# A change to a kernel

A Trainium2 kernel in raw Bass for eight cores. Each change is traced through the code before it is run; then its result is given, and at the end why.

## The inputs

From the reference program:

~~~python
kernel_name = 'mk_decoder_postln_d1_seqx_r8_95b9ea'
~~~

The reference program's inputs, by name, type and shape, before any split over the cores:

~~~text
x: float32 [16, 56, 256]
ctx_2048: float32 [16, 1500, 256]
mask_BxS2_ik0: int32 [16, 1500]
L0_attn_Wq: float32 [256, 256]
L0_attn_bq: float32 [256]
L0_attn_Wk: float32 [256, 128]
L0_attn_bk: float32 [128]
L0_attn_Wv: float32 [256, 128]
L0_attn_bv: float32 [128]
L0_attn_Wo: float32 [256, 256]
L0_attn_bo: float32 [256]
L0_attn_Wr: float32 [256, 16]
L0_attn_br: float32 [16]
L0_xattn_Wq: float32 [256, 256]
L0_xattn_bq: float32 [256]
L0_xattn_Wk: float32 [256, 256]
L0_xattn_bk: float32 [256]
L0_xattn_Wv: float32 [256, 256]
L0_xattn_bv: float32 [256]
L0_xattn_Wo: float32 [256, 256]
L0_xattn_bo: float32 [256]
L0_xattn_ln_gamma: float32 [256]
L0_xattn_ln_beta: float32 [256]
L0_xattn_residual_scale: float32 []
L0_ffn_weight_up: float32 [1024, 256]
L0_ffn_weight_down: float32 [256, 1024]
L0_ffn_norm_weight: float32 [256]
L0_ffn_gamma: float32 [256]
~~~

## The kernel

This version passes the check below. Parts that the changes do not touch are left out, as marked.

~~~python
from contextlib import ExitStack
import numpy as np
import concourse.bass as bass
from concourse import mybir
F32 = mybir.dt.float32
F32R = mybir.dt.float32r
BF16 = mybir.dt.bfloat16
I32 = mybir.dt.int32
ALU = mybir.AluOpType
ACT = mybir.ActivationFunctionType
AX = mybir.AxisListType
CORES = 8
BATCH, SEQ, D = 16, 56, 256
B = BATCH // CORES
CTX = 1500
NH, HD = 16, 16
NKV = 8
HID = 1024
SLOT = 64
KD = D // 128
HB = HID // 128
HG = 4
HN = HID // HG
CT = 125
NT = CTX // CT
NCH = 3
CH = CTX // NCH
TPC = NT // NCH
CHUNKS = B * NCH
PIECES = 2 + TPC
PAIR = 2 * SEQ
HQ = 4 * SEQ
CYCLES = B * NT // 2
RING = 4
PR = 4
CR = 3
CS = 4
WP = 4
HC = CH // 2
BEFORE = 18
LATE = (1, 1, 2, 2, 1, 1, 2, 2, 1, 1, 2, 2)
DOWN_MAGNITUDES = (0, 1, 1, 2)
FIRST_LATE = 3
LOWS = {4: 2, 5: 6}
SUMS_AT = 3
TERNARY_AT = (4, 5, 5, 6, 6, 9, 9, 10)
FINISH_AT = (7, 8)
LATE_ROWS_AT = 3
GAIN_AT = 8
WARM_FIRST, WARM_LOAD, WARM_OUT, WARM_NORM = 14, 6, 3, 23
SCALE = float(HD) ** -0.5
CLIP = 50.0
EXP_MAX = float(np.exp(np.float64(CLIP)))
EXP_MIN = float(np.exp(np.float64(-CLIP)))
NEG = -1e30
MAGIC = 1.5 * 2.0 ** 23
QB = 127.0
R_BV1, R_BO1 = 384, 512
R_BO2, R_LNG, R_LNB, R_NW, R_FG, R_LATE = 0, 256, 512, 768, 1024, 1280
K_ID, K_DH, K_COS, K_SIN = 0, 128, 144, 160
C_BQ2, C_BK2, C_BV2, C_BR, C_RS = 176, 178, 180, 182, 183
C_HALF, C_BQ2H = 184, 186
K_ALL = 188
F_QK, F_ALL = KD * 128, KD * 512
H_ALL = KD * D + KD * HC
def spread(ap, axis, n):
    ap = ap.unsqueeze(axis)
    shape = list(ap.shape)
    shape[axis] = n
    return ap.to_broadcast(shape)
def build(nc, x, first, consts, values_0, ctx_0b, w_k, w_v1, ctx_in, mask, w_o, w_q2, w_o2, w_up, w_down,
          rows_early, rows_late, out):
    with ExitStack() as ctx:
        def sb(name, shape, dt=F32):
            return ctx.enter_context(nc.sbuf_tensor(name, shape, dt))
        def sem(name):
            return ctx.enter_context(nc.semaphore(name))
        SC = ctx.enter_context(nc.psum_tensor("SC", [128, 3, 2, 512], F32))
        A = [ctx.enter_context(nc.psum_tensor(f"A{i}", [128, 512], F32)) for i in range(2)]
        W = [SC[:, 2, i, :] for i in range(2)]
        ring = [W[0], W[1], A[0], A[1]]
        S = [SC[:, i // 2, i % 2, :] for i in range(4)]
        S4 = SC[:, 0:2, :, :].rearrange("p s a n -> p (s a) n")
        consts_sb = sb("consts_sb", [128, KD * 32 + K_ALL])
        w1r = consts_sb[:, 0:KD * 32].rearrange("p (k n) -> p k n", k=KD)
        kc = consts_sb[:, KD * 32:KD * 32 + K_ALL]
        ident = kc[:, K_ID:K_ID + 128]
        d2 = kc[:, C_HALF:C_HALF + 2]
        dh = kc[0:SLOT, K_DH:K_DH + 16]
        rl = sb("rl", [128, R_LATE])
        sgam, lng_rs = (rl[:, r:r + D] for r in (R_FG, R_LNG))
        ones = sb("ones", [128, 128])
# ... lines 93 to 107 left out
        nbr = sb("nbr", [128, 1])
# ... lines 109 to 117 left out
        chi = sb("chi", [128, CS, 2, KD, HC], F32R)
        clo = sb("clo", [128, CS, 2, KD, HC], F32R)
        kst = [sb(f"kst{b}", [128, KD, CTX]) for b in range(B)]
        v2 = [sb(f"v2_{b}", [128, NT, NH // 2, 4, HD]) for b in range(B)]
        with ExitStack() as lent:
            def early(name, shape, dt=F32):
                return lent.enter_context(nc.sbuf_tensor(name, shape, dt))
            first_sb = early("first_sb", [128, F_ALL])
            half0 = early("half0", [128, H_ALL])
            half1 = early("half1", [128, KD, HC])
            wk_raw = early("wk_raw", [128, KD * D])
            wv1 = early("wv1", [128, KD, 128])
            brow = early("brow", [1, R_BO1])
            wo = early("wo", [128, KD, D])
            wq2 = early("wq2", [128, KD, D])
# ... lines 133 to 142 left out
            pT = early("pT", [128, NKV, 128])
            oT = rcos[:, 0:D].rearrange("p (k n) -> p k n", k=KD)
            x1T = qkr[:, 0:D].rearrange("p (k n) -> p k n", k=KD)
            er = early("er", [SLOT, SLOT])
            sg = [early(f"sg{i}", [SLOT, SEQ + 4]) for i in range(3)]
            m8 = early("m8", [SLOT, 8])
            negm = early("negm", [SLOT, SEQ], BF16)
# ... lines 150 to 160 left out
        xTt = first_sb[:, 0:F_QK].rearrange("p (k n) -> p k n", k=KD)
        w1 = first_sb[:, F_QK:F_ALL].rearrange("p (k n) -> p k n", k=KD)
        wv_raw = half0[:, 0:KD * D]
        c0_raw = [half0[:, KD * D:H_ALL].rearrange("p (k n) -> p k n", k=KD), half1[:, :, :]]
# ... lines 165 to 167 left out
        P = [sb(f"P{i}", [CT, NH * SEQ]) for i in range(PR)]
# ... lines 169 to 186 left out
        first_in = sem("first_in")
        consts_in = sem("consts_in")
        brow_in = sem("brow_in")
        wv1_in = sem("wv1_in")
        wk_in = sem("wk_in")
        re_in = sem("re_in")
        x_in = sem("x_in")
# ... lines 194 to 203 left out
        set_ones = sem("set_ones")
# ... lines 205 to 220 left out
        qk_ready = sem("qk_ready")
        route_ready = sem("route_ready")
        v1_ready = sem("v1_ready")
# ... lines 224 to 226 left out
        er_ready = sem("er_ready")
        sig_steps = sem("sig_steps")
        negm_ready = sem("negm_ready")
        sel_ready = sem("sel_ready")
        vbd_ready = [sem(f"vbd_ready{j}") for j in range(2)]
        qT_ready = sem("qT_ready")
        kT_ready = sem("kT_ready")
        qT_copied = sem("qT_copied")
# ... lines 235 to 238 left out
        s1_sub = sem("s1_sub")
# ... lines 240 to 261 left out
        chi0_ready = [sem(f"chi0_ready{h}") for h in range(2)]
        chi_ready = sem("chi_ready")
        chi_late_ready = sem("chi_late_ready")
        clo0_ready = [sem(f"clo0_ready{h}") for h in range(2)]
# ... lines 266 to 296 left out
        VALUES = range(2, PIECES)
        ORDER = [(n, r) for n in range(CHUNKS) for r in ((*VALUES, 0, 1) if n < 2 else (0, 1, *VALUES))]
        RINGS = [i % RING if i < BEFORE else i % 2 for i in range(len(ORDER))]
        def between(c):
            return BEFORE + sum(LATE[:c]), BEFORE + sum(LATE[:c + 1])
        def chunk_in(n):
            return c_in[(n - 1) % CR], 16 * ((n - 1) // CR) + 16
        def high_made(n):
            return (chi_ready, n) if n < FIRST_LATE else (chi_late_ready, n - FIRST_LATE + 1)
        def raw(n):
            return craw[:, (n - 1) % CR, :, :, :]
        def bank_of(i):
            return ring[RINGS[i]]
        def last_piece(ring_bank, end):
            return max((j for j in range(end) if RINGS[j] == ring_bank), default=None)
        def k_count(i):
            return sum(r < 2 for _, r in ORDER[:i + 1])
        def v_count(i):
            return sum(r >= 2 for _, r in ORDER[:i + 1])
        def hT_group(part, g):
            n = HB // HG
            return hT[part][:, n * g:n * g + n, :].rearrange("p k n -> p (k n)")
        def steps_at(c, cycles):
            return [step for step, cycle in enumerate(cycles) if cycle == c]
        def ternary_part(i, part):
            n = KD * HID // WP
            return (up_raw, down_raw)[i], slice(n * part, n * part + n)
        def at(n, r):
            return ORDER.index((n, r))
        def chunk_end(n):
            return max(at(n, r) for r in range(PIECES)) + 1
        block = ctx.enter_context(nc.Block())
        @block.sync
        def _(sp):
            def chunk(n):
                if n > CR:
                    sp.wait_ge(clo_ready, n - CR)
                sp.dma_start(raw(n), ctx_in[n - 1, :, :, :, :]).then_inc(c_in[(n - 1) % CR], 16)
            sp.dma_start(first_sb[:, :], first).then_inc(first_in, 16)
            sp.dma_start(consts_sb[:, :], consts).then_inc(consts_in, 16)
            sp.dma_start(half0[:, :], values_0).then_inc(half_in[0], 16)
            sp.dma_start(half1[:, :, :], ctx_0b).then_inc(half_in[1], 16)
            sp.dma_start(wk_raw[:, :], w_k).then_inc(wk_in, 16)
            chunk(1)
            sp.dma_start(wv1[:, :, :], w_v1).then_inc(wv1_in, 16)
            chunk(2)
            sp.dma_start(wo[:, :, :], w_o).then_inc(wo_in, 16)
            sp.dma_start(xt[:, :], x).then_inc(x_in, 16)
            sp.dma_start(re[:, :], rows_early[R_BO1:R_BO1 + D].partition_broadcast(128)).then_inc(re_in, 16)
            chunk(3)
            sp.dma_start(wq2[:, :, :], w_q2).then_inc(wq2_in, 16)
            sp.dma_start(mski[:, :], mask).then_inc(mask_in, 16)
            sp.dma_start(up_raw[:, :], w_up).then_inc(up_in, 16)
            sp.dma_start(down_raw[:, :], w_down).then_inc(down_in, 16)
            chunk(4)
            sp.dma_start(rl[:, :], rows_late.partition_broadcast(128)).then_inc(rl_in, 16)
            sp.dma_start(wo2[:, :, :], w_o2).then_inc(wo2_in, 16)
            chunk(5)
            sp.wait_ge(y3_ready, 1)
            sp.dma_start(out[0, :, :], y3[0:SEQ, :]).then_inc(y_out, 16)
            sp.wait_ge(y_out, 16 * B)
        @block.tensor
        def _(te):
            def queries_keys():
                te.wait_ge(first_in, 16)
                for k in range(KD):
                    te.matmul(S[2][:, 0:384], xTt[:, k, :], w1[:, k, :], start=k == 0, stop=False)
                te.wait_ge(set_ones, 1)
                te.wait_ge(brow_in, 16)
                te.matmul(S[2][:, 0:384], ones[0:1, :], brow[0:1, 0:384], start=False, stop=True).then_inc(qk_ready, 1)
            def route():
                te.wait_ge(consts_in, 16)
                for b in range(B):
                    for k in range(KD):
                        mm = te.matmul(S[3][32 * b:32 * b + 32, 0:SLOT], w1r[:, k, :],
                                       xTt[:, k, SLOT * b:SLOT * b + SLOT], start=k == 0, stop=k == KD - 1)
                mm.then_inc(route_ready, 1)
            def turn_queries_keys():
                te.wait_ge(roped, 1)
                for j in range(2):
                    mm = te.transpose(S[0][:, 128 * j:128 * j + 128], qkr[:, 128 * j:128 * j + 128], ident)
                mm.then_inc(qT_ready, 1)
                te.transpose(S[1][:, 0:128], qkr[:, 256:384], ident).then_inc(kT_ready, 1)
            def self_scores():
                te.wait_ge(qT_copied, 1)
                te.wait_ge(kbd_ready, 1)
                te.wait_ge(er_ready, 1)
                for j in range(2):
                    for b in range(B):
                        for rg in range(4):
                            rows_g = slice(32 * rg, 32 * rg + 32)
                            mm = te.matmul(S[rg][SLOT * b:SLOT * b + SLOT, PAIR * j:PAIR * j + PAIR],
                                           qT[rows_g, j, SLOT * b:SLOT * b + SLOT], kbd[rows_g, b, :, :],
                                           start=j == 0, stop=False)
                mm.then_inc(s1_dots, 1)
            def masks():
                te.wait_ge(s1_dots, 1)
                te.wait_ge(sel_ready, 1)
                te.wait_ge(negm_ready, 1)
                for j in range(2):
                    for rg in range(4):
                        for e in range(2):
                            for b in range(B):
                                rows_b = slice(32 * b, 32 * b + 32)
                                c = PAIR * j + SEQ * e
                                mm = te.matmul(S[rg][SLOT * b:SLOT * b + SLOT, c:c + SEQ],
                                               sel[rows_b, 4 * rg + 2 * j + e, :], negm[rows_b, :],
                                               start=False, stop=j == e == 1)
                mm.then_inc(s1_ready, 1)
            def self_values():
                te.wait_ge(wv1_in, 16)
                te.wait_ge(s1_sub, 2)
                for b in range(B):
                    for k in range(KD + 1):
                        for j in range(2):
                            o = S[3 - j][SLOT * j:SLOT * j + SLOT, 128 * b:128 * b + 128]
                            if k < KD:
                                te.matmul(o, xTt[:, k, SLOT * b:SLOT * b + SLOT], wv1[:, k, :], start=k == 0, stop=False)
                            else:
                                mm = te.matmul(o, ones[0:1, 0:SLOT], brow[0:1, R_BV1:R_BO1], start=False, stop=True)
                mm.then_inc(v1_ready, 1)
            def turn_exponentials():
                te.wait_ge(p1_exp, 2)
                for g in range(NKV):
                    mm = te.transpose(S[g // 4][:, 128 * (g % 4):128 * (g % 4) + 128],
                                      pe[:, 128 * g:128 * g + 128], ident)
                    if g % 4 == 3:
                        mm.then_inc(pT_ready, 1)
            def self_products():
                for j in range(2):
                    te.wait_ge(vbd_ready[j], 1)
                te.wait_ge(pTa_copied, 1)
                te.wait_ge(pTb_copied, 1)
                for g in range(NKV):
                    for b in range(B):
                        c = 128 * (g // 4) + SLOT * b
                        mm = te.matmul(S[0][32 * (g % 4):32 * (g % 4) + 32, c:c + SLOT], vbd[:, b, g, :],
                                       pT[:, g, SLOT * b:SLOT * b + SLOT], start=True, stop=True)
                mm.then_inc(oT_ready, 1)
            def turn_reciprocals():
                te.wait_ge(p1_wide, 1)
                for h in range(2):
                    mm = te.matmul(S[2][:, 128 * h:128 * h + 128], st_wide[:, 128 * h:128 * h + 128], ident, start=True, stop=True)
                mm.then_inc(recT_ready, 1)
            def self_project():
                te.wait_ge(wo_in, 16)
                te.wait_ge(oT_copied, 1)
                for k in range(KD):
                    mm = te.matmul(S[1][:, 0:D], oT[:, k, :], wo[:, k, :], start=k == 0, stop=k == KD - 1)
                mm.then_inc(o1_ready, 1)
            def turn_rows():
                te.wait_ge(y1_normed, 1)
                for j in range(KD):
                    mm = te.transpose(S[2][:, 128 * j:128 * j + 128], x1[:, 128 * j:128 * j + 128], ident)
                mm.then_inc(x1T_ready, 1)
            def cross_queries():
                te.wait_ge(wq2_in, 16)
                te.wait_ge(x1T_copied, 1)
                for j in range(KD):
                    for k in range(KD):
                        mm = te.matmul(S[3 - 3 * j][:, 0:128], wq2[:, k, 128 * j:128 * j + 128],
                                       x1T[:, k, :], start=k == 0, stop=k == KD - 1)
                    mm.then_inc(q2_ready, 1)
            products = ((0, 0), (1, 0), (0, 1))
            def bank_free(ring_bank, end=len(ORDER)):
                before = last_piece(ring_bank, end)
                if before is not None:
                    if ORDER[before][1] < 2:
                        te.wait_ge(k_ready, k_count(before))
                    else:
                        te.wait_ge(v_ready, v_count(before))
# ... lines 468 to 501 left out
            def parts(first, last, steps):
                for s in steps:
                    for i in range(first, last):
                        product(i, s)
            def pieces(first, last):
                for i in range(first, last):
                    parts(i, i + 1, range(3))
            def scores(c):
                b, i = divmod(2 * c, NT)
                if i % TPC == 0:
                    te.wait_ge(k_ready, max(k_count(at(b * NCH + i // TPC, r)) for r in range(2)))
                if c == 0:
                    for k in range(KD):
                        te.wait_ge(qbd_ready[k], 2)
                else:
                    te.wait_ge(p2_exp, 2 * c)
                for h in range(2):
                    for r in range(KD):
                        for rg in range(4):
                            rows_g = slice(32 * rg, 32 * rg + 32)
                            n = HQ * h + PAIR * r
                            mm = te.matmul(S[rg][0:CT, n:n + PAIR], kst[b][rows_g, r, CT * (i + h):CT * (i + h) + CT],
                                           qbd[rows_g, b, r, :, :], start=h == r == 0, stop=h == r == 1)
                mm.then_inc(s2_ready, 1)
# ... lines 526 to 547 left out
            def out_bias():
                te.wait_ge(rl_in, 16)
                te.wait_ge(wo2_in, 16)
                te.wait_ge(num_steps, 2)
                te.matmul(A[0][:, 0:D], ones[0:1, :], rl[0:1, R_BO2:R_BO2 + D], start=True, stop=False)
                for k in range(KD):
                    te.matmul(A[0][:, 0:D], spread(kc[:, C_BV2 + k], 1, 128), wo2[:, k, :], start=False, stop=False)
            def out_project():
                te.wait_ge(num_steps, 3)
                for k in range(KD):
                    te.wait_ge(o2_ready, k + 1)
                    mm = te.matmul(A[0][:, 0:D], o2T[:, k, :], wo2[:, k, :], start=False, stop=k == KD - 1)
                mm.then_inc(d3_ready, 1)
            def keep_warm(bank, n):
                for _ in range(n):
                    te.matmul(bank[:, 0:512], warm_w[:, :], spread(warm_w[:, :], 1, 4), start=True, stop=True)
            te.wait_ge(set_warm, 1)
            keep_warm(S[0], WARM_FIRST)
            queries_keys()
            route()
            keep_warm(S[0], WARM_LOAD)
            parts(0, 2, (0,))
            turn_queries_keys()
            parts(2, 4, (0,))
            parts(0, 4, (1,))
            self_scores()
            parts(0, 2, (2,))
            parts(4, 6, (0,))
            parts(2, 4, (2,))
            masks()
            parts(4, 6, (1, 2))
            parts(6, 8, range(3))
            self_values()
            turn_exponentials()
            parts(8, 10, range(2))
            self_products()
            turn_reciprocals()
            parts(8, 10, (2,))
            pieces(10, 11)
            self_project()
            pieces(11, 14)
            turn_rows()
            pieces(14, 16)
            cross_queries()
            pieces(16, BEFORE)
            for c in range(CYCLES):
                scores(c)
                if c > 0:
# ... lines 596 to 598 left out
                if c == SUMS_AT:
                    bank_free(3)
                    te.wait_ge(w_abs, 2 * WP)
                    te.matmul(A[1][:, 0:2 * WP], ones[:, :], wsum[:, :, :].rearrange("p i w -> p (i w)"),
                              start=True, stop=True).then_inc(w_sums, 1)
            weigh(B * NT - 2)
            weigh(B * NT - 1)
# ... lines 606 to 619 left out
            def turn(g):
                te.wait_ge(h_ready, g + 1)
                for k in range(HN // 128):
                    mm = te.transpose(turned[g][:, 128 * k:128 * k + 128], th[:, HN * g + 128 * k:HN * g + 128 * k + 128],
                                      ident)
                mm.then_inc(hT_ready, 1)
            def down(g, part):
                te.wait_ge((hThi_ready, hTlo_ready)[part], g + 1)
                for k in range(HB // HG * g, HB // HG * (g + 1)):
                    mm = te.matmul(W[1][:, 0:D], hT[part][:, k, :], wdn[:, k, :],
                                   start=part == 0 and k == 0, stop=part == 1 and k == HB - 1)
                return mm
# ... lines 632 to 641 left out
        def _(se):
            def split_weights(i):
                hi, r = ((wv[0], wv_raw), (wk[0], wk_raw[:, :]))[i]
                se.wait_ge((half_in[0], wk_in)[i], 16)
                se.copy(hi[:, :, :].rearrange("p k n -> p (k n)"), r).then_inc(whi_ready, 1)
            def self_values(j):
                rows_j = slice(SLOT * j, SLOT * j + SLOT)
                se.wait_ge(set_zero, 4)
                se.wait_ge(v1_ready, 1)
                se.copy(vbd[rows_j, :, :, HD * j:HD * j + HD].rearrange("p b g d -> p (b g) d"),
                        S[3 - j][rows_j, 0:D].rearrange("p (h d) -> p h d", d=HD)).then_inc(vbd_ready[j], 1)
            def take_piece(i):
                n, r = ORDER[i]
                b, c = divmod(n, NCH)
                bank = bank_of(i)
                se.wait_ge(piece_ready, i + 1)
                if r < 2:
                    se.activation(kst[b][:, r, CH * c:CH * c + CH], bank[:, 0:CH], ACT.Identity,
                                  bias=kc[:, C_BK2 + r:C_BK2 + r + 1]).then_inc(k_ready, 1)
                else:
                    se.copy(v2[b][0:CT, TPC * c + r - 2, :, 0:4:3, :],
                            bank[0:CT, 0:D].rearrange("p (g e d) -> p g e d", e=2, d=HD)).then_inc(v_ready, 1)
            def take_pieces(first, last):
                for i in range(first, last):
                    take_piece(i)
            def split_high(n):
                arrived, count = chunk_in(n)
                se.wait_ge(arrived, count)
                se.copy(chi[:, n % CS, :, :, :], raw(n)).then_inc(chi_ready, 1)
            def magnitudes(part):
                n = KD * HID // WP
                cols = slice(n * part, n * part + n)
                se.wait_ge(up_in, 16)
                se.activation(wup[:, :, :].rearrange("p k n -> p (k n)")[:, cols], up_raw[:, cols], ACT.Abs,
                              accum_out=wsum[:, 0, part:part + 1]).then_inc(w_abs, 1)
            def self_exponentials(j):
                se.wait_ge(s1_sub, j + 1)
                se.activation(pe4[:, :, j, :], pe4[:, :, j, :], ACT.Exp, scale=SCALE).then_inc(p1_exp, 1)
            def exponentials(t):
                se.wait_ge(s2_ready, t // 2 + 1)
                if t >= PR:
                    se.wait_ge(pv_done, t - PR + 1)
                n = HQ * (t % 2)
                o = P[t % PR][:, :].rearrange("p (g n) -> p g n", g=4)
                for g in (slice(0, 2), slice(2, 4)) if t == B * NT - 1 else (slice(0, 4),):
                    se.activation(o[:, g, :], S4[0:CT, g, n:n + HQ], ACT.Exp, bias=mbias[:, t:t + 1],
                                  scale=mscale[:, t:t + 1]).then_inc(p2_exp, 1)
            se.dma_start(brow[:, :], rows_early[0:R_BO1].partition_broadcast(1)).then_inc(brow_in, 16)
            se.wait_ge(set_ones, 2)
            se.activation(table[:, :], neg_half[:, :], ACT.Exp)
            se.wait_ge(set_cols, 1)
            se.wait_ge(route_ready, 1)
            se.activation(er[:, :], S[3][0:SLOT, 0:SLOT], ACT.Exp, bias=nbr[0:SLOT, :], scale=-1.0).then_inc(er_ready, 1)
            split_weights(0)
            se.wait_ge(half_in[1], 16)
            se.copy(chi[:, 0, 1, :, :], c0_raw[1]).then_inc(chi0_ready[1], 1)
            se.wait_ge(qT_ready, 1)
            se.copy(qT[:, :, :].rearrange("p j n -> p (j n)"), S[0][:, 0:256]).then_inc(qT_copied, 1)
            split_weights(1)
            split_high(1)
            take_pieces(0, 4)
            split_high(2)
            self_exponentials(0)
            take_pieces(4, 5)
            self_exponentials(1)
            take_pieces(5, 6)
            self_values(1)
            for h, copied in enumerate((pTa_copied, pTb_copied)):
                se.wait_ge(pT_ready, h + 1)
                se.copy(pT[:, 4 * h:4 * h + 4, :].rearrange("p g n -> p (g n)"), S[h]).then_inc(copied, 1)
            take_pieces(6, 8)
            se.wait_ge(recT_ready, 1)
            se.copy(recT[:, :], S[2][:, 0:D]).then_inc(recT_copied, 1)
            take_pieces(8, 10)
            take_pieces(10, 11)
            for part in range(2):
                magnitudes(part)
            take_pieces(11, 13)
            magnitudes(2)
            take_pieces(13, 14)
            se.wait_ge(x1T_ready, 1)
            se.copy(x1T[:, :, :].rearrange("p j n -> p (j n)"), S[2][:, 0:256]).then_inc(x1T_copied, 1)
            magnitudes(3)
            take_pieces(14, 16)
            src = S[0][:, 0:128].rearrange("p (b q) -> p b q", b=B)[:, :, 0:SEQ]
            se.wait_ge(q2_ready, 2)
            for e in range(2):
                se.activation(qbd[:, :, 1, e, :], src, ACT.Identity, bias=kc[:, C_BQ2H + e:C_BQ2H + e + 1],
                              scale=kc[:, C_HALF + e:C_HALF + e + 1]).then_inc(qbd_ready[1], 1)
            take_pieces(16, BEFORE)
            se.wait_ge(set_mask, 2)
            for c in range(CYCLES):
                exponentials(2 * c)
# ... lines 735 to 742 left out
            se.wait_ge(xqT_ready, 1)
            se.activation(xqT[:, 0, :], W[0][:, 0:128], ACT.Identity, bias=neg_magic[:, :]).then_inc(xqT_copied[0], 1)
            se.wait_ge(s5_ready, 1)
            for g in range(HG):
                se.wait_ge(up_ready, g + 1)
                se.activation(th[:, HN * g:HN * g + HN], S[g][:, 0:HN], ACT.Tanh, scale=s5).then_inc(tanh_ready, 1)
            for g in range(HG):
                se.wait_ge(hT_ready, g + 1)
# ... lines 751 to 754 left out
        def _(ge):
            ge.memset(ones[:, :], 1.0).then_inc(set_ones, 1)
            ge.memset(neg_half[:, :], -0.5).then_inc(set_ones, 1)
            ge.memset(neg_magic[:, :], -MAGIC).then_inc(set_ones, 1)
            ge.memset(half[:, :], 0.5).then_inc(set_ones, 1)
            for b in range(B):
                ge.memset(v2[b][:, :, :, 1:3, :], 1.0).then_inc(set_den, 1)
            def weights_low(i):
                hi, lo, r = ((wv[0], wv[1], wv_raw), (wk[0], wk[1], wk_raw[:, :]))[i]
                ge.wait_ge(whi_ready, i + 1)
                ge.tensor_tensor(lo[:, :, :].rearrange("p k n -> p (k n)"), r,
                                 hi[:, :, :].rearrange("p k n -> p (k n)").bitcast(F32), ALU.subtract)\
                  .then_inc(wlo_ready, 1)
            ge.wait_ge(consts_in, 16)
            ge.tensor_copy(sel[:, :, :], spread(dh, 2, SLOT)).then_inc(sel_ready, 1)
            ge.wait_ge(half_in[0], 16)
            ge.tensor_copy(chi[:, 0, 0, :, :], c0_raw[0]).then_inc(chi0_ready[0], 1)
            weights_low(0)
            ge.wait_ge(chi0_ready[1], 1)
            ge.tensor_tensor(clo[:, 0, 1, :, :], c0_raw[1], chi[:, 0, 1, :, :].bitcast(F32), ALU.subtract)\
              .then_inc(clo0_ready[1], 1)
            weights_low(1)
            ge.wait_ge(x_in, 16)
            ge.wait_ge(re_in, 16)
            ge.wait_ge(s1_sub, 2)
            ge.tensor_tensor(xb[:, :], xt[:, :], re[:, :], ALU.add).then_inc(xb_ready, 1)
            ge.wait_ge(set_ones, 2)
            ge.wait_ge(y1_eps, 1)
            ge.tensor_tensor(rstd1[:, :], eps1[:, :], neg_half[:, :], ALU.pow).then_inc(y1_rstd, 1)
            def late_high(n):
                arrived, count = chunk_in(n)
                ge.wait_ge(arrived, count)
                if n >= CS:
                    ge.wait_ge(piece_ready, chunk_end(n - CS))
                ge.tensor_copy(chi[:, n % CS, :, :, :], raw(n)).then_inc(chi_late_ready, 1)
            ge.wait_ge(y1_normed, 1)
            for n in range(FIRST_LATE, CHUNKS):
                late_high(n)
            for o, of, power, s in ((rstd, eps, neg_half, 1), (root, eps, half, 2), (scale3, eps, neg_half, 2),
                                    (rstd3, eps3, neg_half, 3), (rstd, eps, neg_half, 4)):
                ge.wait_ge(eps_ready, s)
                ge.tensor_tensor(o, of, power[:, :], ALU.pow).then_inc(pow_done, 1)
        @block.vector
        def _(ve):
            heads = "p (h d) -> p h d"
            def split_low(n):
                ve.wait_ge(*high_made(n))
                if n >= CS:
                    ve.wait_ge(piece_ready, chunk_end(n - CS))
                ve.tensor_tensor(clo[:, n % CS, :, :, :], raw(n),
                                 chi[:, n % CS, :, :, :].bitcast(F32), ALU.subtract).then_inc(clo_ready, 1)
            def down_magnitudes(part):
                ve.wait_ge(down_in, 16)
                _, cols = ternary_part(1, part)
                ve.tensor_reduce(wsum[:, 1, part:part + 1], down_raw[:, cols], AX.X, ALU.add,
                                 apply_absolute_value=True).then_inc(w_abs, 1)
            sig = [0]
            def sig_step(ins):
                sig[0] += 1
                ins.then_inc(sig_steps, 1)
            def sig_wait():
                ve.wait_ge(sig_steps, sig[0])
            def route(part):
                if part == 0:
                    ve.wait_ge(er_ready, 1)
                    sig_step(ve.tensor_scalar(er[:, :], er[:, :], 1.0, None, ALU.add))
                    sig_wait()
                    sig_step(ve.reciprocal(sg[0][:, 0:SEQ], er[:, 0:SEQ]))
                elif part <= 4:
                    now, nxt = sg[0 if part == 1 else 1 + part % 2], sg[1 + (part - 1) % 2]
                    sig_wait()
                    sig_step(ve.max(m8[:, :], now[:, :]))
                    sig_wait()
                    sig_step(ve.match_replace(nxt[:, :], m8[:, :], now[:, :], -1.0))
                else:
                    sig_wait()
                    ve.tensor_scalar(negm[:, :], sg[2][:, 0:SEQ], 0.0, NEG, ALU.is_ge, ALU.mult).then_inc(negm_ready, 1)
            def ternary(step):
                i, part = divmod(step, WP)
                r, cols = ternary_part(i, part)
                o = (wup, wdn)[i][:, :, :].rearrange("p k n -> p (k n)")[:, cols]
                below = o if i == 0 else o.bitcast(F32)
                if step == 0:
                    ve.wait_ge(w_bounds, 2)
                ve.tensor_scalar(o, r[:, cols], wneg[:, i:i + 1], None, ALU.is_lt).then_inc(w_below, 1)
                ve.wait_ge(w_below, step + 1)
                ve.scalar_tensor_tensor(o, r[:, cols], wpos[:, i:i + 1], below, ALU.is_gt, ALU.subtract)\
                  .then_inc(w_ternary, 1)
            def queries():
                src = S[3][:, 0:128].rearrange("p (b q) -> p b q", b=B)[:, :, 0:SEQ]
                ve.wait_ge(q2_ready, 1)
                for e in range(2):
                    ve.tensor_scalar(qbd[:, :, 0, e, :], src, kc[:, C_BQ2:C_BQ2 + 1], kc[:, C_HALF + e:C_HALF + e + 1],
                                     ALU.add, ALU.mult).then_inc(qbd_ready[0], 1)
# ... lines 849 to 851 left out
            ve.memset(sg[0][:, SEQ:SEQ + 4], 2.0).then_inc(set_zero, 1)
            ve.memset(vbd[:, :, :, :], 0.0).then_inc(set_zero, 1)
            ve.wait_ge(consts_in, 16)
            ve.tensor_scalar(nbr[:, :], kc[:, C_BR:C_BR + 1], -1.0, None, ALU.mult).then_inc(set_cols, 1)
            ve.wait_ge(qk_ready, 1)
            q3 = S[2][:, 0:384].rearrange(heads, d=HD)
            r3 = qkr[:, :].rearrange(heads, d=HD)
# ... lines 859 to 864 left out
            ve.wait_ge(rope_sin, 2)
            ve.tensor_tensor(qkr[:, :], qkr[:, :], rcos[:, :], ALU.add).then_inc(roped, 1)
            route(0)
            ve.wait_ge(chi0_ready[0], 1)
            ve.tensor_tensor(clo[:, 0, 0, :, :], c0_raw[0], chi[:, 0, 0, :, :].bitcast(F32), ALU.subtract)\
              .then_inc(clo0_ready[0], 1)
            ve.wait_ge(kT_ready, 1)
            ve.tensor_tensor(kbd[:, :, :, :],
                             spread(S[1][:, 0:128].rearrange("p (b k) -> p b k", b=B)[:, :, 0:SEQ], 2, 2),
                             spread(spread(d2, 1, B), 3, SEQ), ALU.mult).then_inc(kbd_ready, 1)
            ve.wait_ge(set_zero, 3)
            for part in range(1, 6):
                route(part)
            split_low(1)
            for j in range(2):
                ve.wait_ge(s1_ready, 1)
                s3 = S4[:, :, PAIR * j:PAIR * j + PAIR].rearrange("p r (e k) -> p r e k", e=2)
                top = st_max[:, 8 * j:8 * j + 8].rearrange("p (r e) -> p r e", e=2)
                ve.tensor_reduce(top, s3, AX.X, ALU.max).then_inc(s1_max, 1)
                ve.wait_ge(s1_max, j + 1)
                ve.tensor_tensor(pe4[:, :, j, :].rearrange("p (r e) k -> p r e k", e=2), s3, spread(top, 3, SEQ),
                                 ALU.subtract).then_inc(s1_sub, 1)
            ve.wait_ge(p1_exp, 2)
            ve.tensor_reduce(st_sum[:, :], pe3, AX.X, ALU.add).then_inc(p1_sum, 1)
            ve.wait_ge(v1_ready, 1)
            ve.tensor_copy(vbd[0:SLOT, :, :, 0:HD].rearrange("p b g d -> p (b g) d"),
                           S[3][0:SLOT, 0:D].rearrange("p (h d) -> p h d", d=HD)).then_inc(vbd_ready[0], 1)
            ve.wait_ge(p1_sum, 1)
            ve.reciprocal(st_rec[:, :], st_sum[:, :]).then_inc(p1_rec, 1)
            ve.wait_ge(p1_rec, 1)
            ve.tensor_copy(st_wide[:, :].rearrange("p (h d) -> p h d", d=HD), spread(st_rec[:, :], 2, HD)).then_inc(p1_wide, 1)
            split_low(2)
            ve.wait_ge(oT_ready, 1)
# ... lines 898 to 900 left out
            ve.wait_ge(xb_ready, 1)
            ve.tensor_tensor(y1, S[1][:, 0:D], xb[:, :], ALU.add).then_inc(y1_ready, 1)
            ve.wait_ge(y1_ready, 1)
            ve.bn_stats(stats1[:, :], y1).then_inc(y1_stats, 1)
            ve.wait_ge(y1_stats, 1)
            ve.bn_aggr(mv1[:, :], stats1[:, :]).then_inc(y1_aggr, 1)
            ve.wait_ge(y1_aggr, 1)
            ve.tensor_scalar(eps1[:, :], mv1[:, 1:2], 1e-5, None, ALU.add).then_inc(y1_eps, 1)
            ve.wait_ge(mask_in, 16)
            ve.tensor_scalar(mbias[:, :], mski[:, :], 0.5, None, ALU.is_gt).then_inc(set_mask, 1)
# ... lines 911 to 919 left out
            def late_rows():
                ve.wait_ge(rl_in, 16)
                ve.wait_ge(set_cols, 2)
                ve.tensor_scalar(lng_rs, lng_rs, rs[:, :], None, ALU.mult).then_inc(gain_ready, 1)
                ve.tensor_tensor(rs2[:, :], rs[:, :], rs[:, :], ALU.mult).then_inc(gain_ready, 1)
                ve.wait_ge(y1_normed, 1)
                ve.tensor_tensor(x1b[:, :], x1[:, :], rl[:, R_LNB:R_LNB + D], ALU.add).then_inc(x1b_ready, 1)
# ... lines 927 to 1000 left out
            def step(ins):
                steps[0] += 1
                ins.then_inc(t_steps, 1)
            def wait_steps():
                ve.wait_ge(t_steps, steps[0])
# ... lines 1006 to 1066 left out
def kernel(**inputs):
# ... lines 1068 to 1070 left out
    def by_partition(w):
        return w.reshape(-1, 128, w.shape[1]).transpose(1, 0, 2)
    def flat(w):
        return by_partition(w).reshape(128, -1)
    order = np.concatenate([np.arange(HD) + HD * h for j in range(2) for h in range(j, NH, 2)])
    w_r = np.zeros((D, 32), np.float32)
    w_r[:, :NH] = a["L0_attn_Wr"]
    p = np.arange(128)[:, None]
    consts = np.zeros((128, K_ALL), np.float32)
# ... lines 1080 to 1084 left out
    for b in range(B):
        r = slice(SLOT * b, SLOT * b + SEQ)
        consts[r, K_COS:K_COS + HD] = np.tile(np.cos(freqs), 2)
# ... lines 1088 to 1095 left out
    consts[:, C_BQ2H:C_BQ2H + 2] = np.where(p // HD % 2 == np.arange(2), a["L0_xattn_bq"].reshape(2, 128).T[:, 1:2], 0)
    wq_k = by_partition(np.concatenate([a["L0_attn_Wq"][:, order], a["L0_attn_Wk"]], 1)).reshape(128, -1)
    shared = {
        "consts": np.concatenate([flat(w_r), consts], 1),
        "w_v1": by_partition(a["L0_attn_Wv"]),
        "w_k": flat(a["L0_xattn_Wk"].T),
        "w_o": by_partition(a["L0_attn_Wo"]),
        "w_q2": by_partition(a["L0_xattn_Wq"].T),
# ... lines 1104 to 1114 left out
    context = a["ctx_2048"].reshape(CORES, B, NCH, 2, HC, KD, 128).transpose(0, 1, 2, 6, 3, 5, 4)
    context = context.reshape(CORES, CHUNKS, 128, 2, KD, HC)
    mask = a["mask_BxS2_ik0"].reshape(CORES, B * NT, CT).transpose(0, 2, 1)
    names = ("x", "first", "consts", "values_0", "ctx_0b", "w_k", "w_v1", "ctx_in", "mask", "w_o", "w_q2", "w_o2", "w_up",
             "w_down", "rows_early", "rows_late")
    feeds = []
    for core in range(CORES):
        first = [by_partition(padded[core].T).reshape(128, -1), wq_k]
        values_0 = [flat(a["L0_xattn_Wv"].T), context[core, 0, :, 0].reshape(128, -1)]
# ... lines 1124 to 1128 left out
    args = [nc.dram_tensor(f"in_{k}", feeds[0][f"in_{k}"].shape, mybir.dt.from_np(feeds[0][f"in_{k}"].dtype),
                           kind="ExternalInput").ap() for k in names]
    out = nc.dram_tensor("out", (B, SEQ, D), F32, kind="ExternalOutput").ap()
# ... lines 1132 to 1135 left out
~~~

## The check

Each version is built for the chip and then run in the instruction-level simulator with its race detector on. The run must end, and the outputs must be finite and agree with the reference within bounds. A version can fail by a data race, a semaphore race, a deadlock, NaN or inf, wrong values, a read of memory that it has not written, or a refusal by the build. The simulator fills memory that was never written with NaN and refuses most reads of bytes that still belong to an earlier tile.

## Change 1, to the kernel above

~~~diff
--- before.py
+++ after.py
@@ -47,7 +47,7 @@
 FINISH_AT = (7, 8)
 LATE_ROWS_AT = 3
 GAIN_AT = 8
-WARM_FIRST, WARM_LOAD, WARM_OUT, WARM_NORM = 14, 6, 3, 23
+WARM_FIRST, WARM_BIAS, WARM_ROPE, WARM_TURN, WARM_OUT, WARM_NORM = 5, 2, 2, 3, 3, 23
 SCALE = float(HD) ** -0.5
 CLIP = 50.0
 EXP_MAX = float(np.exp(np.float64(CLIP)))
@@ -61,6 +61,8 @@
 C_BQ2, C_BK2, C_BV2, C_BR, C_RS = 176, 178, 180, 182, 183
 C_HALF, C_BQ2H = 184, 186
 K_ALL = 188
+L_K, L_V = KD * 32, KD * 32 + K_ALL
+L_ALL = L_V + KD * 128
 F_QK, F_ALL = KD * 128, KD * 512
 H_ALL = KD * D + KD * HC
 def spread(ap, axis, n):
@@ -68,7 +70,7 @@
     shape = list(ap.shape)
     shape[axis] = n
     return ap.to_broadcast(shape)
-def build(nc, x, first, consts, values_0, ctx_0b, w_k, w_v1, ctx_in, mask, w_o, w_q2, w_o2, w_up, w_down,
+def build(nc, x, first, consts, values_0, ctx_0b, w_k, ctx_in, mask, w_o, w_q2, w_o2, w_up, w_down,
           rows_early, rows_late, out):
     with ExitStack() as ctx:
         def sb(name, shape, dt=F32):
@@ -81,9 +83,10 @@
         ring = [W[0], W[1], A[0], A[1]]
         S = [SC[:, i // 2, i % 2, :] for i in range(4)]
         S4 = SC[:, 0:2, :, :].rearrange("p s a n -> p (s a) n")
-        consts_sb = sb("consts_sb", [128, KD * 32 + K_ALL])
-        w1r = consts_sb[:, 0:KD * 32].rearrange("p (k n) -> p k n", k=KD)
-        kc = consts_sb[:, KD * 32:KD * 32 + K_ALL]
+        consts_sb = sb("consts_sb", [128, L_ALL])
+        w1r = consts_sb[:, 0:L_K].rearrange("p (k n) -> p k n", k=KD)
+        kc = consts_sb[:, L_K:L_V]
+        wv1 = consts_sb[:, L_V:L_ALL].rearrange("p (k n) -> p k n", k=KD)
         ident = kc[:, K_ID:K_ID + 128]
         d2 = kc[:, C_HALF:C_HALF + 2]
         dh = kc[0:SLOT, K_DH:K_DH + 16]
@@ -126,7 +129,6 @@
             half0 = early("half0", [128, H_ALL])
             half1 = early("half1", [128, KD, HC])
             wk_raw = early("wk_raw", [128, KD * D])
-            wv1 = early("wv1", [128, KD, 128])
             brow = early("brow", [1, R_BO1])
             wo = early("wo", [128, KD, D])
             wq2 = early("wq2", [128, KD, D])
@@ -143,7 +145,7 @@
             pT = early("pT", [128, NKV, 128])
             oT = rcos[:, 0:D].rearrange("p (k n) -> p k n", k=KD)
             x1T = qkr[:, 0:D].rearrange("p (k n) -> p k n", k=KD)
-            er = early("er", [SLOT, SLOT])
+            er = W[1][0:SLOT, 0:SLOT]
             sg = [early(f"sg{i}", [SLOT, SEQ + 4]) for i in range(3)]
             m8 = early("m8", [SLOT, 8])
             negm = early("negm", [SLOT, SEQ], BF16)
@@ -187,7 +189,6 @@
         first_in = sem("first_in")
         consts_in = sem("consts_in")
         brow_in = sem("brow_in")
-        wv1_in = sem("wv1_in")
         wk_in = sem("wk_in")
         re_in = sem("re_in")
         x_in = sem("x_in")
@@ -228,7 +229,7 @@
         sig_steps = sem("sig_steps")
         negm_ready = sem("negm_ready")
         sel_ready = sem("sel_ready")
-        vbd_ready = [sem(f"vbd_ready{j}") for j in range(2)]
+        vbd_ready = sem("vbd_ready")
         qT_ready = sem("qT_ready")
         kT_ready = sem("kT_ready")
         qT_copied = sem("qT_copied")
@@ -338,7 +339,6 @@
             sp.dma_start(half1[:, :, :], ctx_0b).then_inc(half_in[1], 16)
             sp.dma_start(wk_raw[:, :], w_k).then_inc(wk_in, 16)
             chunk(1)
-            sp.dma_start(wv1[:, :, :], w_v1).then_inc(wv1_in, 16)
             chunk(2)
             sp.dma_start(wo[:, :, :], w_o).then_inc(wo_in, 16)
             sp.dma_start(xt[:, :], x).then_inc(x_in, 16)
@@ -358,17 +358,19 @@
         @block.tensor
         def _(te):
             def queries_keys():
+                te.wait_ge(set_ones, 1)
+                te.wait_ge(brow_in, 16)
+                te.matmul(S[2][:, 0:384], ones[0:1, :], brow[0:1, 0:384], start=True, stop=False)
+                keep_warm(A[1], WARM_BIAS)
                 te.wait_ge(first_in, 16)
                 for k in range(KD):
-                    te.matmul(S[2][:, 0:384], xTt[:, k, :], w1[:, k, :], start=k == 0, stop=False)
-                te.wait_ge(set_ones, 1)
-                te.wait_ge(brow_in, 16)
-                te.matmul(S[2][:, 0:384], ones[0:1, :], brow[0:1, 0:384], start=False, stop=True).then_inc(qk_ready, 1)
+                    mm = te.matmul(S[2][:, 0:384], xTt[:, k, :], w1[:, k, :], start=False, stop=k == KD - 1)
+                mm.then_inc(qk_ready, 1)
             def route():
                 te.wait_ge(consts_in, 16)
                 for b in range(B):
                     for k in range(KD):
-                        mm = te.matmul(S[3][32 * b:32 * b + 32, 0:SLOT], w1r[:, k, :],
+                        mm = te.matmul(W[0][32 * b:32 * b + 32, 0:SLOT], w1r[:, k, :],
                                        xTt[:, k, SLOT * b:SLOT * b + SLOT], start=k == 0, stop=k == KD - 1)
                 mm.then_inc(route_ready, 1)
             def turn_queries_keys():
@@ -380,7 +382,6 @@
             def self_scores():
                 te.wait_ge(qT_copied, 1)
                 te.wait_ge(kbd_ready, 1)
-                te.wait_ge(er_ready, 1)
                 for j in range(2):
                     for b in range(B):
                         for rg in range(4):
@@ -404,18 +405,17 @@
                                                start=False, stop=j == e == 1)
                 mm.then_inc(s1_ready, 1)
             def self_values():
-                te.wait_ge(wv1_in, 16)
-                te.wait_ge(s1_sub, 2)
                 for b in range(B):
                     for k in range(KD + 1):
                         for j in range(2):
-                            o = S[3 - j][SLOT * j:SLOT * j + SLOT, 128 * b:128 * b + 128]
+                            o = A[0][SLOT * j:SLOT * j + SLOT, 128 * b:128 * b + 128]
                             if k < KD:
                                 te.matmul(o, xTt[:, k, SLOT * b:SLOT * b + SLOT], wv1[:, k, :], start=k == 0, stop=False)
                             else:
                                 mm = te.matmul(o, ones[0:1, 0:SLOT], brow[0:1, R_BV1:R_BO1], start=False, stop=True)
                 mm.then_inc(v1_ready, 1)
             def turn_exponentials():
+                te.wait_ge(s1_sub, 2)
                 te.wait_ge(p1_exp, 2)
                 for g in range(NKV):
                     mm = te.transpose(S[g // 4][:, 128 * (g % 4):128 * (g % 4) + 128],
@@ -423,8 +423,6 @@
                     if g % 4 == 3:
                         mm.then_inc(pT_ready, 1)
             def self_products():
-                for j in range(2):
-                    te.wait_ge(vbd_ready[j], 1)
                 te.wait_ge(pTa_copied, 1)
                 te.wait_ge(pTb_copied, 1)
                 for g in range(NKV):
@@ -562,34 +560,35 @@
                 for _ in range(n):
                     te.matmul(bank[:, 0:512], warm_w[:, :], spread(warm_w[:, :], 1, 4), start=True, stop=True)
             te.wait_ge(set_warm, 1)
-            keep_warm(S[0], WARM_FIRST)
+            keep_warm(A[1], WARM_FIRST)
             queries_keys()
+            keep_warm(A[1], WARM_ROPE)
             route()
-            keep_warm(S[0], WARM_LOAD)
-            parts(0, 2, (0,))
+            self_values()
             turn_queries_keys()
-            parts(2, 4, (0,))
+            keep_warm(A[1], WARM_TURN)
+            self_scores()
+            te.wait_ge(vbd_ready, 2)
+            te.wait_ge(sig_steps, 2)
+            parts(0, 4, (0,))
             parts(0, 4, (1,))
-            self_scores()
-            parts(0, 2, (2,))
-            parts(4, 6, (0,))
-            parts(2, 4, (2,))
             masks()
-            parts(4, 6, (1, 2))
-            parts(6, 8, range(3))
-            self_values()
+            parts(0, 4, (2,))
+            parts(4, 6, range(3))
+            parts(6, 8, (0,))
             turn_exponentials()
-            parts(8, 10, range(2))
+            parts(6, 8, (1, 2))
+            parts(8, 10, (0,))
             self_products()
             turn_reciprocals()
-            parts(8, 10, (2,))
+            parts(8, 10, (1, 2))
             pieces(10, 11)
             self_project()
-            pieces(11, 14)
+            pieces(11, 13)
             turn_rows()
-            pieces(14, 16)
+            pieces(13, 15)
             cross_queries()
-            pieces(16, BEFORE)
+            pieces(15, BEFORE)
             for c in range(CYCLES):
                 scores(c)
                 if c > 0:
@@ -649,7 +648,7 @@
                 se.wait_ge(set_zero, 4)
                 se.wait_ge(v1_ready, 1)
                 se.copy(vbd[rows_j, :, :, HD * j:HD * j + HD].rearrange("p b g d -> p (b g) d"),
-                        S[3 - j][rows_j, 0:D].rearrange("p (h d) -> p h d", d=HD)).then_inc(vbd_ready[j], 1)
+                        A[0][rows_j, 0:D].rearrange("p (h d) -> p h d", d=HD)).then_inc(vbd_ready, 1)
             def take_piece(i):
                 n, r = ORDER[i]
                 b, c = divmod(n, NCH)
@@ -691,43 +690,44 @@
             se.activation(table[:, :], neg_half[:, :], ACT.Exp)
             se.wait_ge(set_cols, 1)
             se.wait_ge(route_ready, 1)
-            se.activation(er[:, :], S[3][0:SLOT, 0:SLOT], ACT.Exp, bias=nbr[0:SLOT, :], scale=-1.0).then_inc(er_ready, 1)
+            se.activation(er, W[0][0:SLOT, 0:SLOT], ACT.Exp, bias=nbr[0:SLOT, :], scale=-1.0).then_inc(er_ready, 1)
+            for j in range(2):
+                self_values(j)
+            se.wait_ge(qT_ready, 1)
+            se.copy(qT[:, :, :].rearrange("p j n -> p (j n)"), S[0][:, 0:256]).then_inc(qT_copied, 1)
             split_weights(0)
             se.wait_ge(half_in[1], 16)
             se.copy(chi[:, 0, 1, :, :], c0_raw[1]).then_inc(chi0_ready[1], 1)
-            se.wait_ge(qT_ready, 1)
-            se.copy(qT[:, :, :].rearrange("p j n -> p (j n)"), S[0][:, 0:256]).then_inc(qT_copied, 1)
             split_weights(1)
             split_high(1)
-            take_pieces(0, 4)
-            split_high(2)
+            take_pieces(0, 2)
             self_exponentials(0)
-            take_pieces(4, 5)
+            take_pieces(2, 4)
             self_exponentials(1)
-            take_pieces(5, 6)
-            self_values(1)
+            take_pieces(4, 6)
             for h, copied in enumerate((pTa_copied, pTb_copied)):
                 se.wait_ge(pT_ready, h + 1)
                 se.copy(pT[:, 4 * h:4 * h + 4, :].rearrange("p g n -> p (g n)"), S[h]).then_inc(copied, 1)
             take_pieces(6, 8)
+            split_high(2)
             se.wait_ge(recT_ready, 1)
             se.copy(recT[:, :], S[2][:, 0:D]).then_inc(recT_copied, 1)
             take_pieces(8, 10)
             take_pieces(10, 11)
-            for part in range(2):
-                magnitudes(part)
+            magnitudes(0)
             take_pieces(11, 13)
-            magnitudes(2)
-            take_pieces(13, 14)
+            magnitudes(1)
             se.wait_ge(x1T_ready, 1)
             se.copy(x1T[:, :, :].rearrange("p j n -> p (j n)"), S[2][:, 0:256]).then_inc(x1T_copied, 1)
-            magnitudes(3)
-            take_pieces(14, 16)
+            take_pieces(13, 15)
+            magnitudes(2)
             src = S[0][:, 0:128].rearrange("p (b q) -> p b q", b=B)[:, :, 0:SEQ]
             se.wait_ge(q2_ready, 2)
             for e in range(2):
                 se.activation(qbd[:, :, 1, e, :], src, ACT.Identity, bias=kc[:, C_BQ2H + e:C_BQ2H + e + 1],
                               scale=kc[:, C_HALF + e:C_HALF + e + 1]).then_inc(qbd_ready[1], 1)
+            take_pieces(15, 16)
+            magnitudes(3)
             take_pieces(16, BEFORE)
             se.wait_ge(set_mask, 2)
             for c in range(CYCLES):
@@ -817,7 +817,7 @@
             def route(part):
                 if part == 0:
                     ve.wait_ge(er_ready, 1)
-                    sig_step(ve.tensor_scalar(er[:, :], er[:, :], 1.0, None, ALU.add))
+                    sig_step(ve.tensor_scalar(er, er, 1.0, None, ALU.add))
                     sig_wait()
                     sig_step(ve.reciprocal(sg[0][:, 0:SEQ], er[:, 0:SEQ]))
                 elif part <= 4:
@@ -865,9 +865,6 @@
             ve.wait_ge(rope_sin, 2)
             ve.tensor_tensor(qkr[:, :], qkr[:, :], rcos[:, :], ALU.add).then_inc(roped, 1)
             route(0)
-            ve.wait_ge(chi0_ready[0], 1)
-            ve.tensor_tensor(clo[:, 0, 0, :, :], c0_raw[0], chi[:, 0, 0, :, :].bitcast(F32), ALU.subtract)\
-              .then_inc(clo0_ready[0], 1)
             ve.wait_ge(kT_ready, 1)
             ve.tensor_tensor(kbd[:, :, :, :],
                              spread(S[1][:, 0:128].rearrange("p (b k) -> p b k", b=B)[:, :, 0:SEQ], 2, 2),
@@ -875,7 +872,9 @@
             ve.wait_ge(set_zero, 3)
             for part in range(1, 6):
                 route(part)
-            split_low(1)
+            ve.wait_ge(chi0_ready[0], 1)
+            ve.tensor_tensor(clo[:, 0, 0, :, :], c0_raw[0], chi[:, 0, 0, :, :].bitcast(F32), ALU.subtract)\
+              .then_inc(clo0_ready[0], 1)
             for j in range(2):
                 ve.wait_ge(s1_ready, 1)
                 s3 = S4[:, :, PAIR * j:PAIR * j + PAIR].rearrange("p r (e k) -> p r e k", e=2)
@@ -884,11 +883,9 @@
                 ve.wait_ge(s1_max, j + 1)
                 ve.tensor_tensor(pe4[:, :, j, :].rearrange("p (r e) k -> p r e k", e=2), s3, spread(top, 3, SEQ),
                                  ALU.subtract).then_inc(s1_sub, 1)
+            split_low(1)
             ve.wait_ge(p1_exp, 2)
             ve.tensor_reduce(st_sum[:, :], pe3, AX.X, ALU.add).then_inc(p1_sum, 1)
-            ve.wait_ge(v1_ready, 1)
-            ve.tensor_copy(vbd[0:SLOT, :, :, 0:HD].rearrange("p b g d -> p (b g) d"),
-                           S[3][0:SLOT, 0:D].rearrange("p (h d) -> p h d", d=HD)).then_inc(vbd_ready[0], 1)
             ve.wait_ge(p1_sum, 1)
             ve.reciprocal(st_rec[:, :], st_sum[:, :]).then_inc(p1_rec, 1)
             ve.wait_ge(p1_rec, 1)
@@ -1096,8 +1093,7 @@
     consts[:, C_BQ2H:C_BQ2H + 2] = np.where(p // HD % 2 == np.arange(2), a["L0_xattn_bq"].reshape(2, 128).T[:, 1:2], 0)
     wq_k = by_partition(np.concatenate([a["L0_attn_Wq"][:, order], a["L0_attn_Wk"]], 1)).reshape(128, -1)
     shared = {
-        "consts": np.concatenate([flat(w_r), consts], 1),
-        "w_v1": by_partition(a["L0_attn_Wv"]),
+        "consts": np.concatenate([flat(w_r), consts, flat(a["L0_attn_Wv"])], 1),
         "w_k": flat(a["L0_xattn_Wk"].T),
         "w_o": by_partition(a["L0_attn_Wo"]),
         "w_q2": by_partition(a["L0_xattn_Wq"].T),
@@ -1115,7 +1111,7 @@
     context = a["ctx_2048"].reshape(CORES, B, NCH, 2, HC, KD, 128).transpose(0, 1, 2, 6, 3, 5, 4)
     context = context.reshape(CORES, CHUNKS, 128, 2, KD, HC)
     mask = a["mask_BxS2_ik0"].reshape(CORES, B * NT, CT).transpose(0, 2, 1)
-    names = ("x", "first", "consts", "values_0", "ctx_0b", "w_k", "w_v1", "ctx_in", "mask", "w_o", "w_q2", "w_o2", "w_up",
+    names = ("x", "first", "consts", "values_0", "ctx_0b", "w_k", "ctx_in", "mask", "w_o", "w_q2", "w_o2", "w_up",
              "w_down", "rows_early", "rows_late")
     feeds = []
     for core in range(CORES):
~~~

### Trace

1. Diff in order.
 - The warm-up constants are replaced, and `L_K, L_V, L_ALL` are added.
 - `build` loses `w_v1`. `consts_sb` widens and `wv1` becomes a view of it, so the early buffer `wv1` goes.
 - `er` becomes a view of PSUM bank `W[1]`. Semaphore `wv1_in` goes, `vbd_ready` becomes one semaphore, and the `wv1` DMA goes.
 - `queries_keys` puts the bias first. `route` targets `W[0]`. `self_scores` drops the `er_ready` wait.
 - `self_values` targets `A[0]` and drops two waits. `turn_exponentials` gains `s1_sub`, and `self_products` drops the `vbd_ready` waits.
 - The tensor order changes, with new waits on `vbd_ready` 2 and `sig_steps` 2.
 - Scalar does both value copies and reorders its pieces. Vector moves `clo[:,0,0]` and `split_low(1)` and drops its value copy.
 - The host packs Wv into `consts`.

2. Shapes. B = 2 and KD = 2, so `L_K` = 64, `L_V` = 252 and `L_ALL` = 508. The host concatenates 64 + 188 + 256 columns = 508. The view of 256 columns as `[128, 2, 128]` has the layout that `by_partition` gave. `names` and the `build` parameters both lose `w_v1` at the same place. This agrees.

3. Addresses. `consts_sb` grows by 1024 bytes, early `wv1` returns 1024, and `er` frees 256. `first_sb` through `wk_raw` move up 1024 and `brow` stays. The buffers allocated after `lent` closes start 1024 higher. Do the `P` buffers hit something live? Relative to the start of `lent`, they span 1792 to 16128. The early buffers end at 4096, 8144, 10160, 12224 (`wk_raw`) and 14272 (`brow`), so P[3] covers 1856 bytes of `wo`. `P` is first written after `se.wait_ge(s2_ready, ...)`, which the tensor engine raises after `self_project`, the last reader of `wo`. That closes. Which other buffers overlap beyond 16128 stands in left-out lines.

4. `queries_keys`. The bias matmul now has `start=True` on `S[2][:, 0:384]`, all four quadrants. Two warm matmuls then write `A[1]`, another bank. Their `start` clears bits per bank, so S[2] keeps its own. Both k matmuls have `start=False` and add, and `qk_ready` rides on the last. `ones` and `brow` are waited on first. The sum is unchanged.

5. `route`. The output is `W[0][32b:32b+32, 0:64]`, so b = 0,1 covers partitions 0-63, exactly what the activation reads. The activation writes fp32 to `W[1]`, another bank, which ScalarE may do. Vector then runs `tensor_scalar(er, er, ...)` and `reciprocal` with one PSUM input each, both legal. The `er_ready` wait orders scalar against vector, and `sig_wait()` orders the reciprocal after the add.

6. Was dropping `er_ready` in `self_scores` safe? It guarded scalar's read of S[3], and that read is now of W[0]. S[0] is guarded by `qT_copied`. S[1] is guarded by `kbd_ready`. S[2]'s rope reads feed `roped`, which `turn_queries_keys` waits for. Nothing else printed reads S[3] before the scores.

7. `self_values` on tensor. It needs `wv1` (`consts_in`, waited in `route`), `xTt` (`first_in`), and `ones` and `brow` (waited in `queries_keys`). A[0] has no earlier user. For b=0 the groups j=0 and j=1 alternate on partitions 0-63 and 64-127. The Trainium skill's page "PSUM — Partial Sum Buffer" says `first_mm` clears bits in the bank only for the quadrants written, so each leaves the other's bits set. When b=1 starts, the b=0 groups are closed and only bits are cleared, not data. The values hold.

8. Scalar's `self_values(0)` reads `A[0][0:64, 0:256]` into `vbd[0:64, ..., 0:16]`. `self_values(1)` reads rows 64-127 into columns 16:32. Both wait for `set_zero` 4 and `v1_ready`. They add 1 each, so `vbd_ready` reaches 2, and only scalar raises it. Tensor's wait before the pieces also covers the later `self_products`.

9. Can the first pieces overwrite live banks? Pieces 0-3 use W[0], W[1], A[0] and A[1].
 - `sig_steps` 2 means the add and the reciprocal are complete, which frees W[1].
 - The add waited for `er_ready`, so scalar's read of W[0] is complete too.
 - `vbd_ready` 2 frees A[0].
 - A[1] had only warm writes by the same engine, and the same page says matmuls complete in program order.
 All four banks are closed.

10. Could the start deadlock?
 - Tensor waits for `sig_steps` 2 after `self_scores`. Vector reaches `route(0)` after `roped`, needing only `er_ready`. Scalar gives that after `route_ready` and `set_cols`, and `set_cols` comes before vector's `qk_ready` wait.
 - Scalar then waits for `v1_ready`, which tensor raises before `turn_queries_keys`.
 - Then `qT_ready` follows `roped`, with no return edge.

11. Moved low parts. Vector makes `clo[:,0,0]` after the five route parts, waiting on GpSimd's `chi0_ready[0]`. It needs no tensor work beyond `kT_ready`. So even if pieces 0-3 at step 1 need `clo`, vector delivers it before waiting on `s1_ready`. GpSimd's weight lows need scalar's `split_weights`, both before any piece is taken. `masks` follows parts 0-1 and needs `negm_ready`, already on vector's path.

12. Middle trips.
 - Scalar takes 0-1, exponential 0 (`s1_sub` 1), 2-3, exponential 1, then 4-5. Tensor runs `masks`, step 2 of 0-3, then all of 4-5. Pieces 4,5 need pieces 0,1 taken; 6,7 need 2,3 taken (`v_ready` 3 and 4). All come earlier on scalar.
 - `split_low(1)` needs `chi_ready` 1, issued before piece 0 is taken. Vector does it before waiting for `p1_exp`, so pieces 6-7 have it.
 - The transposes need `p1_exp` 2, and scalar copies S[0], S[1] before taking 6-7.
 - `split_high(2)` comes before scalar's `recT_ready` wait. Vector issues `p1_wide` before `split_low(2)`, so neither waits on the other in a circle.

13. Last trips before the cycles.
 - Piece 12 uses W[0], after piece 8 is taken.
 - Scalar takes through 12, then waits for `x1T_ready`. Tensor runs `turn_rows` exactly after piece 12.
 - Scalar copies x1T, then takes 13-14. Tensor does 13-14 before `cross_queries`, which waits for `x1T_copied`, already issued.
 - Pieces 15-17 need 11, 12 and 13 taken, and all are.
 - `w_abs` still gets four scalar increments, and the wait is for the total of 8.

14. `self_products` writes S[0] after both pT copies. `turn_reciprocals` writes S[2] after `p1_wide`, which follows vector's score reads. S[3] next gets queries after scores vector has read. The removed value groups leave no reader of S[2] or S[3] behind.

15. The interior waits of `product` and the later aliases are left out, and nothing printed contradicts the new order. No printed path yields a fault. The riskiest new access is the first piece's write into W[1] over `er`, closed by `te.wait_ge(sig_steps, 2)`. Next is A[0], closed by `te.wait_ge(vbd_ready, 2)`. The forecast is that the version passes. The residual risk is a shifted overlay or a hidden wait.

Verdict before the run: it passes the check (chance of passing: 80 in 100).

### Result

The version passed the check. It also gave the right result on a Trainium2 chip.

## Why change 1 passed

A near version failed with a data race:

~~~text
PsumBankConflict: PSUM bank conflict (core 0): PE WRITE(SC) and the earlier DVE WRITE(SC) both use PSUM bank 0, partitions 0-31, and nothing orders them: the earlier instruction is DVE instruction #11 and engine PE is only synchronized with DVE instructions through #10.
Prior Instruction I-1565 : DVE TensorScalarPtr wait:S[er_ready]>=1 out=[dt.float32@SC_set+256:[[3072, 64], [1, 64]]] in=[dt.float32@SC_set+256:[[3072, 64], [1, 64]], 1] op0=AluOpType.add reverse0=False op1=AluOpType.bypass reverse1=False apply_transpose=False is_tensor_scalar_addr=False is_scalar_tensor_tensor=False is_tensor_tensor_scan=False negate_second_output=False  update:S[sig_steps]++1
[cut]
~~~

From that version to this one:

~~~diff
--- before.py
+++ after.py
@@ -146,5 +146,5 @@
             oT = rcos[:, 0:D].rearrange("p (k n) -> p k n", k=KD)
             x1T = qkr[:, 0:D].rearrange("p (k n) -> p k n", k=KD)
-            er = S[0][0:SLOT, 256:256 + SLOT]
+            er = W[1][0:SLOT, 0:SLOT]
             sg = [early(f"sg{i}", [SLOT, SEQ + 4]) for i in range(3)]
             m8 = early("m8", [SLOT, 8])
@@ -371,10 +371,9 @@
                 for b in range(B):
                     for k in range(KD):
-                        mm = te.matmul(S[0][32 * b:32 * b + 32, 0:SLOT], w1r[:, k, :],
+                        mm = te.matmul(W[0][32 * b:32 * b + 32, 0:SLOT], w1r[:, k, :],
                                        xTt[:, k, SLOT * b:SLOT * b + SLOT], start=k == 0, stop=k == KD - 1)
                 mm.then_inc(route_ready, 1)
             def turn_queries_keys():
                 te.wait_ge(roped, 1)
-                te.wait_ge(er_ready, 1)
                 for j in range(2):
                     mm = te.transpose(S[0][:, 128 * j:128 * j + 128], qkr[:, 128 * j:128 * j + 128], ident)
@@ -571,4 +570,5 @@
             self_scores()
             te.wait_ge(vbd_ready, 2)
+            te.wait_ge(sig_steps, 2)
             parts(0, 4, (0,))
             parts(0, 4, (1,))
@@ -691,5 +691,5 @@
             se.wait_ge(set_cols, 1)
             se.wait_ge(route_ready, 1)
-            se.activation(er, S[0][0:SLOT, 0:SLOT], ACT.Exp, bias=nbr[0:SLOT, :], scale=-1.0).then_inc(er_ready, 1)
+            se.activation(er, W[0][0:SLOT, 0:SLOT], ACT.Exp, bias=nbr[0:SLOT, :], scale=-1.0).then_inc(er_ready, 1)
             for j in range(2):
                 self_values(j)
~~~

The weak place is `er`, which now lives in PSUM: scalar writes it, then vector adds to it in place and reads it for the reciprocal. The rule is on the skill's PSUM page and in the message: two engines must not use one bank and quadrant without an order between them.

The near version held `er` in `S[0]`. Its message names the DVE add on `er` (DVE #11) and an unordered PE write in bank 0. PE was synchronized only through DVE #10. The PE instruction is cut. It is likely the first transpose of `turn_queries_keys`, which had waited for `roped` and `er_ready`. `roped` comes from the vector instruction before the add, and `er_ready` comes from scalar, so neither covers the add.

Here `er` is in `W[1]`. The transposes write `S[0]` and `S[1]`, so that pair no longer exists. The next tensor write to `W[1]` is piece 1. Before it stands `te.wait_ge(sig_steps, 2)`, and vector raises that count with the add (1) and the reciprocal (2). The add itself waits for `er_ready`, so scalar's read of `W[0]` is over before piece 0 writes there. In the kernel before the change `er` was in SBUF, so vector's work on it touched no bank. This version without the `sig_steps` wait: not run.

The trace in hindsight. The forecast was right. Step 9 decided it: it counted `sig_steps` 2 as the add plus the reciprocal, and tied `W[0]` to `er_ready` and `A[0]` to `vbd_ready` 2. Recounted: 508 columns, 1024 bytes, P of 3584 bytes each and 14336 in all, 14272 and the 1856-byte overlap, `v_ready` 3 and 4, banks of pieces 12 and 15 to 17, `w_abs` 8.

Step 3 takes `P` to begin 1792 bytes after where `lent` began; lines before it are left out. Step 6 on the rope reads of `S[2]`, step 8 on `set_zero` 4, and step 15 on `product` also rest on left-out lines. The pass settles that these raise no fault in the check, and the chip run gave the right result.

To carry over. When a small work buffer moves from SBUF into a PSUM bank, find the last access of every engine to that bank and check that the next matmul or transpose there is ordered after it, for example by a wait for a count raised by that last access or by an instruction that itself waited for it; a count raised by an earlier instruction, or by another engine that has not waited for that access, does not cover it.
